# A change to a kernel

A Trainium2 kernel in Tile for eight cores. Each change is traced through the code before it is run; then its result is given, and at the end why.

## The inputs

From the reference program:

~~~python
kernel_name = 'mk_seq_preln_d2_jaxref_r8_393f93'
~~~

The reference program's inputs, by name, type and shape, before any split over the cores:

~~~text
L0_attn_x: bfloat16 [16, 512, 128]
L0_attn_w_dw: bfloat16 [128, 3]
L0_attn_w_pw: bfloat16 [128, 128]
L0_attn_w_qkv: bfloat16 [384, 128]
L0_attn_w_o: bfloat16 [128, 128]
L0_attn_w_gate: bfloat16 [128, 128]
L0_attn_b_gate: bfloat16 [128]
L0_attn_ln_g: bfloat16 [128]
L0_attn_ln_b: bfloat16 [128]
L0_attn_w_moe_gate: bfloat16 [4, 128]
L0_attn_w1: bfloat16 [4, 512, 128]
L0_attn_b1: bfloat16 [4, 512]
L0_attn_w2: bfloat16 [4, 128, 512]
L0_attn_b2: bfloat16 [4, 128]
L0_ffn_gate_w: bfloat16 [8, 128]
L0_ffn_expert_w1: bfloat16 [8, 128, 256]
L0_ffn_expert_w2: bfloat16 [8, 256, 128]
L0_ffn_ln_gamma: bfloat16 [128]
L0_ffn_ln_beta: bfloat16 [128]
L1_attn_Wq: bfloat16 [128, 128]
L1_attn_Wk: bfloat16 [128, 128]
L1_attn_Wv: bfloat16 [128, 128]
L1_ffn_wr: bfloat16 [128, 8]
L1_ffn_br: bfloat16 [8]
L1_ffn_w1: bfloat16 [8, 128, 512]
L1_ffn_b1: bfloat16 [8, 512]
L1_ffn_w2: bfloat16 [8, 512, 128]
L1_ffn_b2: bfloat16 [8, 128]
~~~

## The kernel

This version passes the check below.

~~~python
import numpy as np
from contextlib import ExitStack
from concourse import mybir
BF = mybir.dt.bfloat16
F16 = mybir.dt.float16
F32 = mybir.dt.float32
AF = mybir.ActivationFunctionType
OP = mybir.AluOpType
AX = mybir.AxisListType
D = 128
NB = 2
T = 512
NC = 4
H = 16
PTG = (7,)
WARM = 8
ORDER = "a0 w b0 a1 q0 c0 p k M0 M2 b1 q1 d0 M1 M3 c1 d1 l e0 R0 e1 R1 X0 X1 g0 g1 S0 S1 Y0 Y1"
def input_shard_spec():
    return {"L0_attn_x": (("core_a", "core_b", "hbm"), None, None)}
def _consts():
    ca, cb, c32 = {}, {}, {}
    p = np.arange(128)
    ca["ident"] = np.eye(128)
    ca["rot"] = np.zeros((128, 128))
    for i in range(64):
        ca["rot"][2 * i + 1, 2 * i] = -1.0
        ca["rot"][2 * i, 2 * i + 1] = 1.0
    ca["sel0"] = (p[:, None] == 0) * np.ones((1, 128))
    inv = (1.0 / 10000.0 ** (np.arange(0, 8, 2, dtype=np.float32) / np.float32(8))).astype(np.float32)
    theta = (np.arange(T, dtype=np.float32)[None, :] * inv[(p % 8) // 2][:, None]).astype(np.float32)
    cb["cos"] = np.cos(theta.astype(np.float64))
    cb["sin"] = np.sin(theta.astype(np.float64))
    cb["mask64"] = ((p % 64)[:, None] <= np.arange(64)[None, :])
    cb["bd"] = (p[:, None] // 8 == np.arange(144)[None, :] // 9)
    cb["upper"] = (p[:, None] < p[None, :])
    c32["ident32"] = np.eye(128)
    c32["center"] = np.eye(128) - 1.0 / 128.0
    c32["slotp"] = p[:, None] + 128.0 * np.arange(8)[None, :]
    c32["hm"] = ((p % 32)[:, None] // 8 == np.arange(4)[None, :])
    c32["ebase"] = np.broadcast_to(128.0 * np.arange(8)[None, :], (128, 8))
    c32["rev"] = np.broadcast_to(8.0 - np.arange(8)[None, :], (128, 8))
    return ca, cb, c32
def kernel(tc, ins, outs):
    nc = tc.nc
    with ExitStack() as es:
        final = build(tc, ins, es)
        gather(tc, es, final, outs[0])
def gather(tc, es, final, out):
    nc = tc.nc
    pool = es.enter_context(tc.sbuf_pool(name="gat", bufs=1))
    o = out.rearrange("(r b) (p c) d -> b p r c d", b=NB, c=NC)
    every = [pool.tile([128, 8, 2 * D], BF, name=f"every{k}") for k in range(4)]
    with tc.collective(replica_groups=[list(range(8))], shared_outs=[e[:] for e in every], sems=4) as cc:
        for k in range(4):
            cc.remote_dma_broadcast_einops(
                every[k][:], final[k // 2][k % 2][:].rearrange("p c d -> p (c d)"),
                remote_sem=cc.sems[k], repeat="R p f -> S p R f")
        for k in range(4):
            cc.wait_inc(cc.sems[k], 16, acquire=[every[k][:]])
            cs = slice(2 * (k % 2), 2 * (k % 2) + 2)
            for q in range(2):
                nc.sync.dma_start(out=o[k // 2, :, 4 * q:4 * q + 4, cs], in_=every[k][:, 4 * q:4 * q + 4].rearrange("p r (c d) -> p r c d", d=D))
def build(tc, ins, es, dbg=None):
    nc = tc.nc
    V, S, G, P = nc.vector, nc.scalar, nc.gpsimd, nc.tensor
    wp = es.enter_context(tc.sbuf_pool(name="wp", bufs=1))
    ps = es.enter_context(tc.psum_pool(name="ps", bufs=2))
    cur = [0]
    def sm(dt=F32, n=512):
        return ps.tile([128, n], dt, name="sm%d" % cur[0], bufs=4)
    cnt = [0]
    def sb(shape, dt, name):
        cnt[0] += 1
        return wp.tile(shape, dt, name=f"{name}_{cnt[0]}")
    NBUF = {"k1": 9, "k2": 6, "hid": 4, "PT": 1, "m2": 4, "xs": 4, "qm": 1, "state": 1}
    def sh(shape, dt, name):
        return wp.tile(shape, dt, name=name + "_%d" % cur[0], bufs=NBUF[name])
    def k1(shape, dt=F16):
        n = int(np.prod(shape[1:]))
        v = sh([128, 576], dt, "k1")[:, :n]
        if len(shape) == 3:
            v = v.rearrange("p (a b) -> p a b", b=shape[2])
        elif len(shape) == 4:
            v = v.rearrange("p (a b c) -> p a b c", b=shape[2], c=shape[3])
        return v
    def k2(shape):
        t = sh([128, NC, D], F32, "k2")
        return t if len(shape) == 3 else t[:].rearrange("p a b -> p (a b)")
    xin = []
    for b in range(NB):
        cur[0] = b
        xin.append(k1([128, NC, D], BF))
    ca, cb, c32 = _consts()
    nhalf = sb([128, 4], F32, "nhalf")
    V.memset(nhalf[:], -0.5)
    def cload(dct, dt, npdt, name):
        offs, n = {}, 0
        for k, v in dct.items():
            offs[k] = (n, v.shape[1])
            n += v.shape[1]
        arr = np.concatenate([np.asarray(v, dtype=np.float64) for v in dct.values()], axis=1).astype(npdt)
        t = sb([128, n], dt, name)
        nc.sync.dma_start(out=t[:], in_=nc.inline_tensor(arr, name=name)[:, :])
        return {k: t[:, o:o + w] for k, (o, w) in offs.items()}
    wnat = sb([128, 7, D], BF, "wnat")
    wdw = sb([128, 3], BF, "wdw")
    rows = sb([14, D], BF, "rows")
    b1n = sb([4, 512], BF, "b1n")
    RB, RG, RE, RR, RB2, RC2 = 0, 512, 640, 768, 776, 1288
    row1 = sb([128, 1288 + 1024], BF, "row1")
    gb1 = sb([128, 512], BF, "gb1")
    e8 = sb([128, 1024], F16, "e8")
    iota = sb([128, 1024], F16, "iota")
    ones = sb([128, 128], F16, "ones")
    frac = sb([128, 512], F16, "frac")
    ld = nc.sync.dma_start
    V.memset(row1[:], 0.0)
    V.memset(ones[:], 1.0)
    V.memset(frac[:], 1.0 / 128.0)
    G.memset(gb1[:], 0.0)
    G.iota(iota[:], pattern=[[1, 1024]], base=0, channel_multiplier=0, allow_small_or_imprecise_dtypes=True)
    G.memset(e8[:], 0.0)
    warm = ps.tile([128, 512], F32, name="sm0", bufs=4)
    for i in range(WARM):
        P.matmul(warm[:], ones[:], frac[:], start=True, stop=True)
    for b in range(NB):
        ld(out=xin[b][:], in_=ins["L0_attn_x"][b].rearrange("(p c) d -> p c d", c=NC))
    k16 = cload(ca, F16, np.float16, "ca")
    k32 = cload(c32, F32, np.float32, "c32")
    ld(out=wnat[:, 0], in_=ins["L0_attn_w_pw"][:, :])
    ld(out=wdw[:], in_=ins["L0_attn_w_dw"][:, :])
    ld(out=wnat[:, 1:4], in_=ins["L0_attn_w_qkv"].rearrange("(k p) d -> p k d", p=128))
    k16.update(cload(cb, F16, np.float16, "cb"))
    wr = sb([128, 8], BF, "wr")
    ld(out=wr[:], in_=ins["L1_ffn_wr"][:, :])
    ld(out=wnat[:, 4], in_=ins["L0_attn_w_gate"][:, :])
    ld(out=wnat[:, 5], in_=ins["L0_attn_w_o"][:, :])
    ld(out=rows[0:1], in_=ins["L0_attn_ln_g"][:].unsqueeze(0))
    ld(out=rows[1:2], in_=ins["L0_attn_ln_b"][:].unsqueeze(0))
    ld(out=rows[2:6], in_=ins["L0_attn_w_moe_gate"][:, :])
    ld(out=rows[6:14], in_=ins["L0_ffn_gate_w"][:, :])
    ld(out=row1[0:1, RB:RB + 512].rearrange("p (c d) -> p c d", d=D), in_=ins["L0_attn_b_gate"][:].unsqueeze(0).unsqueeze(1).broadcast_to([1, 4, 128]))
    ld(out=b1n[:], in_=ins["L0_attn_b1"][:, :])
    cur[0] = 0
    w1n = sh([128, 4, 512], BF, "hid")
    ld(out=w1n[:], in_=ins["L0_attn_w1"].rearrange("e (p f) d -> p e (f d)", f=4))
    cur[0] = 1
    w2n = sh([128, 4, 512], BF, "hid")
    ld(out=w2n[:], in_=ins["L0_attn_w2"].rearrange("e p f -> p e f"))
    ld(out=row1[0:1, RB2:RB2 + 512], in_=ins["L0_attn_b2"].rearrange("e d -> (e d)").unsqueeze(0))
    ld(out=row1[0:1, RG:RG + 128], in_=ins["L0_ffn_ln_gamma"][:].unsqueeze(0))
    ld(out=row1[0:1, RE:RE + 128], in_=ins["L0_ffn_ln_beta"][:].unsqueeze(0))
    ld(out=row1[0:1, RR:RR + 8], in_=ins["L1_ffn_br"][:].unsqueeze(0))
    fw1 = sb([128, 8, 256], BF, "fw1")
    ld(out=fw1[:], in_=ins["L0_ffn_expert_w1"].rearrange("e p h -> p e h"))
    fw2 = sb([128, 8, 256], BF, "fw2")
    ld(out=fw2[:], in_=ins["L0_ffn_expert_w2"].rearrange("e (p f) d -> p e (f d)", f=2))
    wqk = sb([128, 2, D], BF, "wqk")
    ld(out=wqk[:, 0], in_=ins["L1_attn_Wq"][:, :])
    ld(out=wqk[:, 1], in_=ins["L1_attn_Wk"][:, :])
    ld(out=wnat[:, 6], in_=ins["L1_attn_Wv"][:, :])
    gw1 = sb([128, 8, 512], BF, "gw1")
    ld(out=gw1[:], in_=ins["L1_ffn_w1"].rearrange("e p f -> p e f"))
    gw2 = sb([128, 8, 512], BF, "gw2")
    ld(out=gw2[:], in_=ins["L1_ffn_w2"].rearrange("e (p f) d -> p e (f d)", f=4))
    ld(out=row1[0:1, RC2:RC2 + 1024], in_=ins["L1_ffn_b2"].rearrange("e d -> (e d)").unsqueeze(0))
    ld(out=gb1[0:8], in_=ins["L1_ffn_b1"][:, :])
    ident = k16["ident"]
    ident32 = k32["ident32"]
    eidx = sb([128, 32], F16, "eidx")
    identb = sb([128, 128], BF, "identb")
    sel0 = sb([128, 128], BF, "sel0")
    wdw32 = sb([128, 3], F32, "wdw32")
    wconv = sb([128, 3, D], BF, "wconv")
    def prep_conv():
        V.tensor_copy(out=identb[:], in_=ident)
        V.tensor_copy(out=wdw32[:], in_=wdw[:])
        pt = sm(BF, 1024)
        P.transpose(pt[:, 0:128], wnat[:, 0], identb[:])
        for j in range(3):
            V.tensor_scalar(wconv[:, j], pt[:, 0:128], wdw32[:, j:j + 1], None, op0=OP.mult)
        V.tensor_copy(out=sel0[:], in_=k16["sel0"])
    wT = sb([128, 6, D], BF, "wT")
    colw = sb([128, 32], F32, "colw")
    wmg = sb([128, 4], BF, "wmg")
    def prep_w():
        pt = sm(BF, 1024)
        for i in range(1, 6):
            P.transpose(pt[:, i * 128 - 128:i * 128], wnat[:, i], identb[:])
        S.activation(wT[:, 0:4], pt[:, 0:512].rearrange("p (a b) -> p a b", b=128), AF.Copy)
        S.activation(wT[:, 4], pt[:, 384:512], AF.Copy, scale=-1.0)
        S.activation(wT[:, 5], pt[:, 512:640], AF.Copy, scale=0.5)
    def late_consts():
        V.tensor_copy(out=eidx[:].rearrange("p (c e) -> p c e", e=8), in_=iota[:, 0:8].unsqueeze(1).broadcast_to([128, NC, 8]))
        V.tensor_copy(out=e8[0:8].rearrange("p (e i) -> p e i", i=128), in_=ident[0:8, 0:8].unsqueeze(2).broadcast_to([8, 8, 128]))
    def prep_cols():
        pt = sm(BF, 1024)
        P.transpose(pt[:, 0:14], rows[:], identb[0:14, 0:14])
        for f in range(4):
            P.transpose(pt[:, 16 + 4 * f:20 + 4 * f], b1n[:].rearrange("e (p f) -> e f p", f=4)[:, f], identb[0:4, 0:4])
        V.tensor_copy(out=colw[:, 0:14], in_=pt[:, 0:14])
        V.tensor_copy(out=colw[:, 16:32], in_=pt[:, 16:32])
        V.tensor_copy(out=wmg[:], in_=pt[:, 2:6])
    def ln_stats(src, b, tag):
        st = sb([128, NC, 6], F32, "st" + tag)
        mv = sb([128, NC, 2], F32, "mv" + tag)
        for c in range(NC):
            V.bn_stats(st[:, c], src[:, c])
        for c in range(NC):
            V.bn_aggr(mv[:, c], st[:, c])
        return mv
    def rsqrt(mv, tag, pre=None, eps=1e-5):
        ve = sb([128, NC], F32, "ve" + tag)
        V.tensor_scalar(ve[:], mv[:, :, 1] if pre is None else pre[:], eps, None, op0=OP.add)
        rs = sb([128, NC], F32, "rs" + tag)
        G.tensor_tensor(rs[:], ve[:], nhalf[:], op=OP.pow)
        return rs
    def c4(t):
        return t.rearrange("p (c d) -> p c d", d=128)
    X1, X2, X3, X4 = {}, {}, {}, {}
    st = [dict() for _ in range(NB)]
    junk = sb([128, 4], F16, "junk")
    def stage_a(b):
        s = st[b]
        mv = ln_stats(xin[b], b, "a")
        rs = rsqrt(mv, "a")
        a32 = k2([128, NC, D])
        for c in range(NC):
            V.tensor_scalar(a32[:, c], xin[b][:, c], mv[:, c, 0:1], rs[:, c:c + 1], op0=OP.subtract, op1=OP.mult)
        p = sm()
        for c in range(NC):
            P.transpose(p[:, c * 128:(c + 1) * 128], a32[:, c], ident32)
        if b == 0:
            prep_conv()
        aT = k1([128, 2 + T], F16)
        V.memset(aT[:, 0:2], 0.0)
        S.activation(aT[:, 2:2 + T].rearrange("d (p c) -> d c p", c=NC), c4(p[:]), AF.Copy)
        px = sm()
        P.matmul(px[:], ident, aT[:, 2:2 + T], start=True, stop=False)
        for j in range(3):
            P.matmul(px[:], wconv[:, j], aT[:, j:j + T], start=False, stop=(j == 2))
        x1T = k1([128, 1 + T], F16)
        S.activation(x1T[:, 1:], px[:], AF.Copy)
        V.tensor_copy(out=x1T[:, 0:1], in_=x1T[:, 1:2])
        py = sm()
        for c in range(NC):
            for j in range(3):
                P.matmul(py[:, c * 128:(c + 1) * 128], aT[:, c + j:c + j + 509:4], wconv[:, j], start=(j == 0), stop=(j == 2))
        x1 = k2([128, NC, D])
        V.tensor_tensor(x1[:], a32[:], c4(py[:]), op=OP.add)
        s["x1"], s["x1T"] = x1, x1T
        xx = k2([128, NC, D])
        G.tensor_tensor(xx[:], xin[b][:], x1[:], op=OP.add)
        s["xx"] = xx
    def stage_b(b):
        s = st[b]
        x1T = s["x1T"]
        for nm, wi in (("q", 0), ("k", 1)):
            p = sm()
            P.matmul(p[:], wT[:, wi], x1T[:, 1:], start=True, stop=True)
            r = k1([128, T], F16)
            S.activation(r[:], p[:], AF.Copy)
            u = k1([128, T], F16)
            w = k1([128, T], F16)
            V.tensor_tensor(u[:], r[:], k16["cos"], op=OP.mult)
            V.tensor_tensor(w[:], r[:], k16["sin"], op=OP.mult)
            pr = sm()
            P.matmul(pr[:], ident, u[:], start=True, stop=False)
            P.matmul(pr[:], k16["rot"], w[:], start=False, stop=False)
            P.matmul(pr[:], ones[:], frac[:], start=False, stop=True)
            e = k2([128, T])
            S.activation(e[:], pr[:], AF.Exp, bias=-1.0)
            phi = k1([128, T], F16)
            V.scalar_tensor_tensor(phi[:], e[:], 1.0, pr[:], op0=OP.min, op1=OP.max)
            s[nm] = phi
        pv = sm()
        for c in range(NC):
            P.matmul(pv[:, c * 128:(c + 1) * 128], x1T[:, 1 + c * 128:1 + (c + 1) * 128], wT[:, 2], start=True, stop=True)
        v9 = []
        for r in range(2):
            v = k1([128, NC, H, 9], F16)
            G.memset(v[:], 0.0)
            sl = slice(64 * r, 64 * r + 64)
            G.memset(v[sl, :, :, 8:9], 1.0)
            S.activation(v[sl, :, :, 0:8], pv[sl].rearrange("p (c h d) -> p c h d", c=NC, d=8), AF.Copy)
            v9.append(v)
        s["v9"] = v9
        pk = sm(F16, 1024)
        for c in range(NC):
            P.transpose(pk[:, c * 128:(c + 1) * 128], s["k"][:, c * 128:(c + 1) * 128], ident)
        kT = k1([128, NC, D], F16)
        S.activation(kT[:], c4(pk[:, :T]), AF.Copy)
        s["kT"] = kT
        qm = sh([128, 8, 4, 64], F16, "qm")
        for j in range(4):
            V.tensor_scalar(qm[:, :, j, :], s["q"][:].rearrange("p (s q) -> p s q", q=64), k32["hm"][:, j:j + 1], None, op0=OP.mult)
        s["qm"] = qm
    w1T = sb([128, 16, D], BF, "w1T")
    w2T = sb([128, 16, D], BF, "w2T")
    def c_state(b):
        s = st[b]
        kT, v9 = s["kT"], s["v9"]
        state = sh([128, 7, 144], F16, "state")
        for g0 in range(0, 7, 3):
            n = min(3, 7 - g0)
            pst = sm()
            for i in range(n):
                sub = g0 + i + 1
                terms = [(c, r) for c in range(NC) for r in range(2) if 2 * c + r < sub]
                for k, (c, r) in enumerate(terms):
                    P.matmul(pst[:, i * 144:(i + 1) * 144], kT[:, c], v9[r][:, c].rearrange("p h m -> p (h m)"),
                             start=(k == 0), stop=(k == len(terms) - 1))
            V.tensor_tensor(state[:, g0:g0 + n], pst[:, :n * 144].rearrange("p (i m) -> p i m", m=144),
                            k16["bd"].unsqueeze(1).broadcast_to([128, n, 144]), op=OP.mult)
        s["state"] = state
        s["at"] = sb([128, NC, D], F16, "at")
    def c_scores(b, half):
            s = st[b]
            qm = s["qm"]
            pm = []
            tiles = [sm() for _ in range(4)]
            for pp in range(2):
                for r in range(2):
                    sub = half * 4 + pp * 2 + r
                    for g in range(4):
                        P.matmul(tiles[g][64 * r:64 * r + 64, pp * 256:pp * 256 + 256],
                                 s["k"][32 * g:32 * g + 32, sub * 64:(sub + 1) * 64],
                                 qm[32 * g:32 * g + 32, sub].rearrange("p j q -> p (j q)"), start=True, stop=True)
            mk = k16["mask64"].unsqueeze(1).broadcast_to([128, 8, 64])
            pm = [None] * 4
            for g in (0, 3, 2, 1):
                m = sh([128, 2, 4, 64], F16, "m2")
                mv = m[:].rearrange("p b c d -> p (b c) d")
                if g % 2 == 0:
                    V.tensor_tensor(mv, tiles[g][:].rearrange("p (a d) -> p a d", d=64), mk, op=OP.mult)
                else:
                    raw = k1([128, 8, 64], F16)
                    S.activation(raw[:], tiles[g][:].rearrange("p (a d) -> p a d", d=64), AF.Copy)
                    (V if g == 1 else G).tensor_tensor(mv, raw[:], mk, op=OP.mult)
                pm[g] = m
            s["pm"] = pm
    def c_out(b, half):
            s = st[b]
            v9, pm, state, at = s["v9"], s["pm"], s["state"], s["at"]
            po = sm()
            av = [None, None]
            for r in range(2):
                sl = slice(64 * r, 64 * r + 64)
                mm = []
                for pp in (1, 0):
                    c = half * 2 + pp
                    sub = 2 * c + r
                    if sub > 0:
                        mm.append((po[sl, pp * 144:pp * 144 + 144], s["q"][:, sub * 64:(sub + 1) * 64], state[:, sub - 1]))
                av[r] = mm
            for g in (0, 2, 1, 3):
                for r in range(2):
                    sl = slice(64 * r, 64 * r + 64)
                    for pp in range(2):
                        for j in range(4):
                            h = 4 * g + j
                            av[r].append((po[sl, pp * 144 + h * 9:pp * 144 + h * 9 + 9], pm[g][:, pp, j], v9[r][:, half * 2 + pp, h]))
            n0 = [len(a) - 32 for a in av]
            for lo in range(-1, 4):
                for r in range(2):
                    part = av[r][:n0[r]] if lo < 0 else av[r][n0[r] + 8 * lo:n0[r] + 8 * lo + 8]
                    for k, (o_, l_, r_) in enumerate(part):
                        P.matmul(o_, l_, r_, start=(lo < 0 and k == 0), stop=(lo == 3 and k == 7))
            pov = po[:, :288].rearrange("p (c h m) -> p c h m", c=2, m=9)
            den = sb([128, 2, H], F32, "den")
            V.tensor_scalar(den[:], pov[:, :, :, 8], 1e-6, None, op0=OP.add)
            V.reciprocal(den[:], den[:])
            V.tensor_tensor(at[:, half * 2:half * 2 + 2].rearrange("p c (h m) -> p c h m", m=8), pov[:, :, :, 0:8],
                            den[:].unsqueeze(3).broadcast_to([128, 2, H, 8]), op=OP.mult)
    def stage_c(b):
        c_state(b)
        for h in range(2):
            c_scores(b, h)
            c_out(b, h)
    def stage_C():
        def go(f, b, *a):
            cur[0] = b
            with nc.named_scope("c%d" % b):
                f(b, *a)
        with tc.manual_schedule(engines={mybir.EngineType.PE}):
            go(c_state, 0)
            prep_moe(0)
            go(c_scores, 0, 0)
            go(c_state, 1)
            prep_moe(1)
            go(c_scores, 1, 0)
            go(c_out, 0, 0)
            prep_moe(2)
            go(c_scores, 0, 1)
            go(c_out, 1, 0)
            prep_moe(3)
            go(c_scores, 1, 1)
            go(c_out, 0, 1)
            go(c_out, 1, 1)
    def stage_q(b):
        s = st[b]
        x1T = s["x1T"]
        pg = sm()
        for c in range(NC):
            o = pg[:, c * 128:(c + 1) * 128]
            P.matmul(o, x1T[:, 1 + c:c + 510:4], wT[:, 3], start=(c == 0), stop=False)
            P.matmul(o, x1T[:, c:c + 509:4], wT[:, 4], start=False, stop=False)
        P.matmul(pg[:], sel0[:], row1[:, RB:RB + 512], start=False, stop=True)
        th = k1([128, NC, D], F16)
        S.activation(th[:], c4(pg[:]), AF.Tanh, scale=0.5)
        s["th"] = th
    def stage_d(b):
        s = st[b]
        th = s["th"]
        p = sm(F16, 1024)
        for c in range(NC):
            P.transpose(p[:, c * 128:(c + 1) * 128], s["at"][:, c], ident)
        atT = k1([128, T], F16)
        S.activation(atT[:], p[:, :T], AF.Copy)
        po = sm()
        for c in range(NC):
            P.matmul(po[:, c * 128:(c + 1) * 128], atT[:, c:c + 509:4], wT[:, 5], start=True, stop=True)
        ga = k2([128, NC, D])
        V.scalar_tensor_tensor(ga[:], th[:], 1.0, c4(po[:]), op0=OP.add, op1=OP.mult)
        x2 = k2([128, NC, D])
        V.tensor_tensor(x2[:], s["x1"][:], ga[:], op=OP.add)
        G.tensor_tensor(s["xx"][:], s["xx"][:], ga[:], op=OP.add)
        mv = ln_stats(x2, b, "d")
        rs = rsqrt(mv, "d")
        z = k1([128, NC, D], F16)
        for c in range(NC):
            V.tensor_scalar(z[:, c], x2[:, c], mv[:, c, 0:1], rs[:, c:c + 1], op0=OP.subtract, op1=OP.mult)
        p = sm(F16, 1024)
        for c in range(NC):
            P.transpose(p[:, c * 128:(c + 1) * 128], z[:, c], ident)
        hT = k1([128, T], F16)
        S.activation(hT[:], p[:, :T], AF.Identity, scale=colw[:, 0:1], bias=colw[:, 1:2])
        s["hT"] = hT
        pw = sm()
        for c in range(NC):
            P.matmul(pw[:, c * 4:c * 4 + 4], hT[:, c * 128:(c + 1) * 128], wmg[:], start=True, stop=True)
        lg = pw[:, :16].rearrange("p (c e) -> p c e", e=4)
        mx = sb([128, NC], F32, "mx")
        V.tensor_reduce(mx[:], lg, axis=AX.X, op=OP.max)
        ex = sb([128, NC, 4], F32, "ex")
        V.tensor_tensor(ex[:], lg, mx[:].unsqueeze(2).broadcast_to([128, NC, 4]), op=OP.subtract)
        gwt = sb([128, NC, 4], F32, "gwt")
        exp_tanh(gwt, ex, [128, NC, 4])
        sm_ = sb([128, NC], F32, "smx")
        V.tensor_reduce(sm_[:], gwt[:], axis=AX.X, op=OP.add)
        V.reciprocal(sm_[:], sm_[:])
        V.tensor_tensor(gwt[:], gwt[:], sm_[:].unsqueeze(2).broadcast_to([128, NC, 4]), op=OP.mult)
        s["gw"] = gwt
    def exp_tanh(out, x, shape):
        t = sb(shape, F32, "tx")
        S.activation(t[:], x[:], AF.Tanh, scale=0.5)
        dn = sb(shape, F32, "dn")
        V.tensor_scalar(dn[:], t[:], -1.0, 1.0, op0=OP.mult, op1=OP.add)
        V.reciprocal(dn[:], dn[:])
        V.scalar_tensor_tensor(out[:], t[:], 1.0, dn[:], op0=OP.add, op1=OP.mult)
    def prep_moe(part):
        src, hf = part // 2, part % 2
        dst = (w1T, w2T)[src]
        p = sm(BF, 1024)
        for i in range(8):
            k = hf * 8 + i
            a = w1n[:, k // 4, (k % 4) * 128:(k % 4) * 128 + 128] if src == 0 else w2n[:, k // 4, k % 4:k % 4 + 509:4]
            P.transpose(p[:, i * 128:(i + 1) * 128], a, identb[:])
        S.activation(dst[:, hf * 8:hf * 8 + 8], p[:].rearrange("p (a b) -> p a b", b=128), AF.Copy)
    def stage_e(b):
        s = st[b]
        hT = s["hT"]
        x = sb([128, NC, D], F32, "X1")
        for e in range(4):
            hid = sh([128, 4, T], F16, "hid")
            for f in range(4):
                p = sm()
                P.matmul(p[:], w1T[:, e * 4 + f], hT[:], start=True, stop=True)
                S.activation(hid[:, f], p[:], AF.Silu, bias=colw[:, 16 + 4 * f + e:17 + 4 * f + e])
            p = sm()
            for c in range(NC):
                for f in range(4):
                    P.matmul(p[:, c * 128:(c + 1) * 128], hid[:, f, c * 128:(c + 1) * 128], w2T[:, e * 4 + f], start=(c == 0 and f == 0), stop=False)
            P.matmul(p[:], sel0[:], row1[:, RB2 + e * 128:RB2 + e * 128 + 128].unsqueeze(1).broadcast_to([128, NC, 128]), start=False, stop=True)
            for c in range(NC):
                V.scalar_tensor_tensor(x[:, c], p[:, c * 128:(c + 1) * 128], s["gw"][:, c, e:e + 1],
                                       s["xx"][:, c] if e == 0 else x[:, c], op0=OP.mult, op1=OP.add)
        X1[b] = x
        if b == NB - 1:
            preload(hid[:, 3, 0:4], AF.Gelu)
    def preload(src, fn):
        S.activation(junk[:], src, fn)
    gwc = sb([128, 2, 8], F32, "gwc")
    gB = sb([128, 264], F32, "gB")
    MT = sb([128, D], F16, "MT")
    wvT = sb([128, D], BF, "wvT")
    def prep_late():
        wr32 = sb([128, 8], F32, "wr32")
        V.tensor_copy(out=wr32[:], in_=wr[:])
        p = sm()
        P.matmul(p[:, 0:8], k32["center"], colw[:, 6:14], start=True, stop=True)
        P.matmul(p[:, 8:16], k32["center"], wr32[:], start=True, stop=True)
        V.tensor_copy(out=gwc[:], in_=p[:, :16].rearrange("p (a e) -> p a e", e=8))
        p = sm()
        P.matmul(p[:, 0:264], sel0[:], row1[:, RG:RG + 264], start=True, stop=True)
        V.tensor_copy(out=gB[:], in_=p[:, :264])
        p = sm()
        P.matmul(p[:, 0:128], wqk[:, 0], wqk[:, 1], start=True, stop=True)
        V.tensor_copy(out=MT[:], in_=p[:, :128])
        p = sm(BF, 1024)
        P.transpose(p[:, :128], wnat[:, 6], identb[:])
        V.tensor_copy(out=wvT[:], in_=p[:, :128])
    def route(b, X, li):
        s = st[b]
        tg = "r%d" % li
        mv = ln_stats(X, b, tg)
        rs = rsqrt(mv, tg)
        z = k1([128, NC, D], F16)
        p = sm()
        for c in range(NC):
            P.transpose(p[:, c * 128:(c + 1) * 128], X[:, c], ident32)
        XT = k2([128, T])
        S.activation(XT[:], p[:], AF.Copy)
        pl = sm()
        for c in range(NC):
            P.matmul(pl[:, c * 8:(c + 1) * 8], XT[:, c * 128:(c + 1) * 128], gwc[:, li], start=True, stop=True)
        plv = pl[:, :32].rearrange("p (c e) -> p c e", e=8)
        bc = lambda t: t[:].unsqueeze(2).broadcast_to([128, NC, 8])
        kb = lambda n: k32[n].unsqueeze(1).broadcast_to([128, NC, 8])
        key = plv
        if li == 1:
            sd = sb([128, NC], F32, "sd")
            brs = sb([128, NC, 8], F32, "brs")
            V.scalar_tensor_tensor(sd[:], mv[:, :, 1], 1e-5, rs[:], op0=OP.add, op1=OP.mult)
            V.tensor_tensor(brs[:], bc(sd), gB[:, 256:264].unsqueeze(1).broadcast_to([128, NC, 8]), op=OP.mult)
            lg = sb([128, NC, 8], F32, "lg")
            V.tensor_tensor(lg[:], plv, brs[:], op=OP.add)
            key = lg[:]
        nm = sb([128, NC], F32, "nm")
        V.scalar_tensor_tensor(nm[:], mv[:, :, 0], -1.0, rs[:], op0=OP.mult, op1=OP.mult)
        for c in range(NC):
            G.tensor_scalar(z[:, c], X[:, c], rs[:, c:c + 1], nm[:, c:c + 1], op0=OP.mult, op1=OP.add)
        mx = sb([128, NC], F32, "mx")
        V.tensor_reduce(mx[:], key, axis=AX.X, op=OP.max)
        eq = sb([128, NC, 8], F32, "eq")
        V.tensor_tensor(eq[:], key, bc(mx), op=OP.is_ge)
        V.tensor_tensor(eq[:], eq[:], kb("rev"), op=OP.mult)
        mw = sb([128, NC], F32, "mw")
        V.tensor_reduce(mw[:], eq[:], axis=AX.X, op=OP.max)
        oh = sb([128, NC, 8], F16, "oh")
        V.tensor_tensor(oh[:], eq[:], bc(mw), op=OP.is_equal)
        ohf = oh[:].rearrange("p c e -> p (c e)")
        pr = sm()
        P.matmul(pr[:, 0:32], ones[:], eidx[:], start=True, stop=False)
        P.matmul(pr[:, 0:32], k16["upper"], ohf, start=False, stop=False)
        for d in range(1, NC):
            P.matmul(pr[:, d * 8:32], ones[:], ohf[:, 0:32 - d * 8], start=False, stop=(d == NC - 1))
        rk = sb([128, NC, 8], F32, "rk")
        V.tensor_tensor(rk[:], pr[:, :32].rearrange("p (c e) -> p c e", e=8), oh[:], op=OP.mult)
        slot = sb([128, NC], F32, "slot")
        V.tensor_reduce(slot[:], rk[:], axis=AX.X, op=OP.add)
        s16 = sb([128, NC], F16, "s16")
        G.tensor_copy(out=s16[:], in_=slot[:])
        sc = None
        if li == 0:
            df = sb([128, NC, 8], F32, "df")
            V.tensor_tensor(df[:], plv, bc(mx), op=OP.subtract)
            G.tensor_tensor(df[:], df[:], bc(rs), op=OP.mult)
            ex = sb([128, NC, 8], F32, "exl")
            exp_tanh(ex, df, [128, NC, 8])
            ssum = sb([128, NC], F32, "ssum")
            V.tensor_reduce(ssum[:], ex[:], axis=AX.X, op=OP.add)
            V.tensor_scalar(ssum[:], ssum[:], 1e-8, 1.0, op0=OP.mult, op1=OP.add)
            sc = sb([128, NC], F32, "sc")
            V.scalar_tensor_tensor(sc[:], ssum[:], 1e-5, ssum[:], op0=OP.mult, op1=OP.mult)
        return z, (slot, s16), sc
    def dispatch(z, slot):
        Pm = [sh([128, 2, 1024], F16, "hid") for _ in range(2)]
        slot, s16 = slot
        for c in range(NC):
            V.tensor_scalar(Pm[c // 2][:, c % 2], iota[:], slot[:, c:c + 1], None, op0=OP.is_equal)
        pb = sm()
        for c in range(NC):
            P.matmul(pb[:, c * 128:(c + 1) * 128], s16[:, c:c + 1].broadcast_to([128, 128]), ident, start=True, stop=True)
        sB = k1([128, T], F16)
        S.activation(sB[:], pb[:], AF.Copy)
        px = [sm(), sm()]
        for c in range(NC):
            for hf in range(2):
                P.matmul(px[hf][:], z[:, c], Pm[c // 2][:, c % 2, hf * 512:(hf + 1) * 512], start=(c == 0), stop=(c == NC - 1))
        xs = [sh([128, 512], F16, "xs") for _ in range(2)]
        S.activation(xs[0][:], px[0][:], AF.Copy)
        S.activation(xs[1][:], px[1][:], AF.Copy)
        PT = sh([128, 8, T], F16, "PT")
        for e in range(8):
            (G if e in PTG else V).tensor_scalar(PT[:, e], sB[:], k32["slotp"][:, e:e + 1], None, op0=OP.is_equal)
        return xs, PT
    def expert(xs, w1, w2, nf, bias, pre):
        hid = [sh([128, 2, 1024], F16, "hid") for _ in range(nf // 2)]
        y = [sh([128, 4, D], F16, "xs") for _ in range(2)]
        for hf in range(2):
            es_ = range(4 * hf, 4 * hf + 4)
            for f in range(nf):
                p = sm()
                for e in es_:
                    P.matmul(p[:, (e % 4) * 128:(e % 4 + 1) * 128], w1[:, e, f:f + nf * 127 + 1:nf], xs[e // 4][:, (e % 4) * 128:(e % 4) * 128 + 128], start=(e % 4 == 0 or not bias), stop=not bias)
                if bias:
                    P.matmul(p[:], gb1[:, f:f + nf * 127 + 1:nf], e8[:, hf * 512:(hf + 1) * 512], start=False, stop=True)
                S.activation(hid[f // 2][:, f % 2, hf * 512:(hf + 1) * 512], p[:], AF.Gelu)
        if pre is not None:
            preload(hid[-1][:, 1, 1020:1024], pre)
        for hf in range(2):
            es_ = range(4 * hf, 4 * hf + 4)
            py = sm()
            for e in es_:
                for f in range(nf):
                    P.matmul(py[:, (e % 4) * 128:(e % 4 + 1) * 128], hid[f // 2][:, f % 2, e * 128:(e + 1) * 128], w2[:, e, f * 128:(f + 1) * 128],
                             start=(f == 0 and (e % 4 == 0 or not bias)), stop=(f == nf - 1 and not bias))
            if bias:
                P.matmul(py[:], sel0[:], row1[:, RC2 + hf * 512:RC2 + (hf + 1) * 512], start=False, stop=True)
            pv = py[:].rearrange("p (e d) -> p e d", d=128)
            if hf == 0:
                S.activation(y[0][:], pv, AF.Copy)
            else:
                V.tensor_copy(out=y[1][:], in_=pv)
        return y
    def combine(y, PT):
        po = sm()
        for hf in range(2):
            for c in range(NC):
                for e in range(4 * hf, 4 * hf + 4):
                    P.matmul(po[:, c * 128:(c + 1) * 128], PT[:, e, c * 128:(c + 1) * 128], y[hf][:, e % 4], start=(c == 0 and e == 0), stop=(c == NC - 1 and e == 7))
        return po
    def stage_R(b):
        st[b]["rf"] = route(b, X1[b], 0)
    def stage_X(b):
        z, slot, sc = st[b]["rf"]
        xb = k2([128, NC, D])
        G.tensor_tensor(xb[:], X1[b][:], gB[:, 128:256].unsqueeze(1).broadcast_to([128, NC, D]), op=OP.add)
        xs, PT = dispatch(z, slot)
        y = expert(xs, fw1, fw2, 2, False, AF.Exp if b == NB - 1 else None)
        po = combine(y, PT)
        o = k2([128, NC, D])
        mv = ln_stats(c4(po[:]), b, "f")
        ve = sb([128, NC], F32, "vef")
        V.tensor_tensor(ve[:], mv[:, :, 1], sc[:], op=OP.add)
        rs = sb([128, NC], F32, "rsf")
        G.tensor_tensor(rs[:], ve[:], nhalf[:], op=OP.pow)
        x = k2([128, NC, D])
        for c in range(NC):
            V.scalar_tensor_tensor(o[:, c], po[:, c * 128:(c + 1) * 128], mv[:, c, 0:1], gB[:, 0:128], op0=OP.subtract, op1=OP.mult)
        for c in range(NC):
            V.scalar_tensor_tensor(x[:, c], o[:, c], rs[:, c:c + 1], xb[:, c], op0=OP.mult, op1=OP.add)
        X2[b] = x
    def stage_g(b):
        X = X2[b]
        mv = ln_stats(X, b, "g")
        rs = rsqrt(mv, "g")
        z = k1([128, NC, D], F16)
        for c in range(NC):
            V.tensor_scalar(z[:, c], X[:, c], mv[:, c, 0:1], rs[:, c:c + 1], op0=OP.subtract, op1=OP.mult)
        p = sm(F16, 1024)
        for c in range(NC):
            P.transpose(p[:, c * 128:(c + 1) * 128], z[:, c], ident)
        zT = k1([128, T], F16)
        S.activation(zT[:], p[:, :T], AF.Copy)
        pg = sm()
        P.matmul(pg[:], MT[:], zT[:], start=True, stop=True)
        gT = k1([128, T], F16)
        S.activation(gT[:], pg[:], AF.Copy)
        pv = sm()
        for c in range(NC):
            P.matmul(pv[:, c * 128:(c + 1) * 128], zT[:, c * 128:(c + 1) * 128], wvT[:], start=True, stop=True)
        v = k1([128, NC, 132], F16)
        G.memset(v[:, :, 128:129], float(np.sqrt(128.0)))
        S.activation(v[:, :, 0:128], c4(pv[:]), AF.Copy)
        nmx = sb([128, NC], BF, "nmx")
        pr = sh([128, NC, T], F16, "qm")
        for c in range(NC):
            pl = sm()
            P.matmul(pl[:], gT[:, c * 128:(c + 1) * 128], zT[:], start=True, stop=True)
            V.tensor_reduce(nmx[:, c:c + 1], pl[:], axis=AX.X, op=OP.max, negate=True)
        for m in range(NC):
            pl = sm()
            P.matmul(pl[:], zT[:, m * 128:(m + 1) * 128], gT[:], start=True, stop=False)
            for c in range(NC):
                P.matmul(pl[:, c * 128:(c + 1) * 128], nmx[:, c:c + 1].broadcast_to([128, 128]), identb[:], start=False, stop=(c == NC - 1))
            S.activation(pr[:, m], pl[:], AF.Exp)
        if b == NB - 1:
            preload(pr[:, NC - 1, 0:4], AF.Gelu)
        x = k2([128, NC, D])
        sme = sb([128, NC], F32, "sme")
        pav = [sm(), sm()]
        for c in range(NC):
            o = pav[c // 2][:, (c % 2) * 129:(c % 2) * 129 + 129]
            for m in range(NC):
                P.matmul(o, pr[:, m, c * 128:(c + 1) * 128], v[:, m, 0:129], start=(m == 0), stop=(m == NC - 1))
            V.reciprocal(sme[:, c:c + 1], o[:, 128:129])
            V.scalar_tensor_tensor(x[:, c], o[:, 0:128], sme[:, c:c + 1], X[:, c], op0=OP.mult, op1=OP.add)
        X3[b] = x
    def stage_S(b):
        st[b]["rh"] = route(b, X3[b], 1)
    def stage_Y(b):
        z, slot, _ = st[b]["rh"]
        xs, PT = dispatch(z, slot)
        y = expert(xs, gw1, gw2, 4, True, None)
        po = combine(y, PT)
        X4[b] = []
        for hf in range(2):
            x = sb([128, 2, D], BF, "X4")
            V.tensor_tensor(x[:], X3[b][:, 2 * hf:2 * hf + 2], c4(po[:])[:, 2 * hf:2 * hf + 2], op=OP.add)
            X4[b].append(x)
    fn = dict(c=stage_c, M=prep_moe, q=stage_q, a=stage_a, b=stage_b, d=stage_d, e=stage_e, R=stage_R, X=stage_X, g=stage_g, S=stage_S, Y=stage_Y)
    pre = dict(C=stage_C, w=prep_w, k=late_consts, l=prep_late, p=prep_cols)
    with tc.block(schedule_with_timeline_sim=True):
        for it in ORDER.split():
            with nc.named_scope(it):
                if len(it) == 1:
                    cur[0] = 0
                    pre[it]()
                else:
                    cur[0] = int(it[1]) % 2
                    fn[it[0]](int(it[1]))
    return X4
~~~

## The check

Each version is built for the chip and then run in the instruction-level simulator with its race detector on. The run must end, and the outputs must be finite and agree with the reference within bounds. A version can fail by a data race, a semaphore race, a deadlock, NaN or inf, wrong values, a read of memory that it has not written, or a refusal by the build. The simulator fills memory that was never written with NaN and refuses most reads of bytes that still belong to an earlier tile. Tile gives a tile its slot at its first write; tiles of one tag take their slots in the order in which the code first writes them, while other ready work may be reordered; a deadlock over slots is found when the kernel is built.

## Change 1, to the kernel above

~~~diff
--- before.py
+++ after.py
@@ -12,6 +12,8 @@
 T = 512
 NC = 4
 H = 16
+CAP = 128
+REDO = 128
 PTG = (7,)
 WARM = 8
 ORDER = "a0 w b0 a1 q0 c0 p k M0 M2 b1 q1 d0 M1 M3 c1 d1 l e0 R0 e1 R1 X0 X1 g0 g1 S0 S1 Y0 Y1"
@@ -69,7 +71,14 @@
     def sm(dt=F32, n=512):
         return ps.tile([128, n], dt, name="sm%d" % cur[0], bufs=4)
     cnt = [0]
+    cache = {}
+    shared = [None]
     def sb(shape, dt, name):
+        if shared[0] is not None:
+            key = (shared[0], name, str(dt), tuple(shape))
+            if key not in cache:
+                cache[key] = wp.tile(shape, dt, name=f"{name}_s{len(cache)}")
+            return cache[key]
         cnt[0] += 1
         return wp.tile(shape, dt, name=f"{name}_{cnt[0]}")
     NBUF = {"k1": 9, "k2": 6, "hid": 4, "PT": 1, "m2": 4, "xs": 4, "qm": 1, "state": 1}
@@ -112,7 +121,7 @@
     e8 = sb([128, 1024], F16, "e8")
     iota = sb([128, 1024], F16, "iota")
     ones = sb([128, 128], F16, "ones")
-    frac = sb([128, 512], F16, "frac")
+    frac = sb([128, 1], F16, "frac")
     ld = nc.sync.dma_start
     V.memset(row1[:], 0.0)
     V.memset(ones[:], 1.0)
@@ -122,7 +131,7 @@
     G.memset(e8[:], 0.0)
     warm = ps.tile([128, 512], F32, name="sm0", bufs=4)
     for i in range(WARM):
-        P.matmul(warm[:], ones[:], frac[:], start=True, stop=True)
+        P.matmul(warm[:], ones[:], frac[:].broadcast_to([128, 512]), start=True, stop=True)
     for b in range(NB):
         ld(out=xin[b][:], in_=ins["L0_attn_x"][b].rearrange("(p c) d -> p c d", c=NC))
     k16 = cload(ca, F16, np.float16, "ca")
@@ -267,7 +276,7 @@
             pr = sm()
             P.matmul(pr[:], ident, u[:], start=True, stop=False)
             P.matmul(pr[:], k16["rot"], w[:], start=False, stop=False)
-            P.matmul(pr[:], ones[:], frac[:], start=False, stop=True)
+            P.matmul(pr[:], ones[:], frac[:].broadcast_to([128, 512]), start=False, stop=True)
             e = k2([128, T])
             S.activation(e[:], pr[:], AF.Exp, bias=-1.0)
             phi = k1([128, T], F16)
@@ -511,6 +520,13 @@
         P.transpose(p[:, :128], wnat[:, 6], identb[:])
         V.tensor_copy(out=wvT[:], in_=p[:, :128])
     def route(b, X, li):
+        if shared[0] is None:
+            shared[0] = "route%d" % b
+            r = route_(b, X, li)
+            shared[0] = None
+            return r
+        return route_(b, X, li)
+    def route_(b, X, li):
         s = st[b]
         tg = "r%d" % li
         mv = ln_stats(X, b, tg)
@@ -555,12 +571,18 @@
         P.matmul(pr[:, 0:32], k16["upper"], ohf, start=False, stop=False)
         for d in range(1, NC):
             P.matmul(pr[:, d * 8:32], ones[:], ohf[:, 0:32 - d * 8], start=False, stop=(d == NC - 1))
+        for d in range(NC):
+            P.matmul(pr[:, 32:40], ones[:], ohf[:, d * 8:d * 8 + 8], start=(d == 0), stop=(d == NC - 1))
         rk = sb([128, NC, 8], F32, "rk")
         V.tensor_tensor(rk[:], pr[:, :32].rearrange("p (c e) -> p c e", e=8), oh[:], op=OP.mult)
         slot = sb([128, NC], F32, "slot")
         V.tensor_reduce(slot[:], rk[:], axis=AX.X, op=OP.add)
         s16 = sb([128, NC], F16, "s16")
         G.tensor_copy(out=s16[:], in_=slot[:])
+        peak = sb([128, 1], F32, "peak%d" % li)
+        V.tensor_reduce(peak[:], pr[:, 32:40], axis=AX.X, op=OP.max)
+        s["peak%d" % li] = peak
+        s["oh%d" % li] = oh
         sc = None
         if li == 0:
             df = sb([128, NC, 8], F32, "df")
@@ -571,7 +593,7 @@
             ssum = sb([128, NC], F32, "ssum")
             V.tensor_reduce(ssum[:], ex[:], axis=AX.X, op=OP.add)
             V.tensor_scalar(ssum[:], ssum[:], 1e-8, 1.0, op0=OP.mult, op1=OP.add)
-            sc = sb([128, NC], F32, "sc")
+            sc = sb([128, NC], F32, "sc%d" % b)
             V.scalar_tensor_tensor(sc[:], ssum[:], 1e-5, ssum[:], op0=OP.mult, op1=OP.mult)
         return z, (slot, s16), sc
     def dispatch(z, slot):
@@ -635,11 +657,13 @@
         st[b]["rf"] = route(b, X1[b], 0)
     def stage_X(b):
         z, slot, sc = st[b]["rf"]
-        xb = k2([128, NC, D])
-        G.tensor_tensor(xb[:], X1[b][:], gB[:, 128:256].unsqueeze(1).broadcast_to([128, NC, D]), op=OP.add)
         xs, PT = dispatch(z, slot)
         y = expert(xs, fw1, fw2, 2, False, AF.Exp if b == NB - 1 else None)
         po = combine(y, PT)
+        norm_out(b, po, sc)
+    def norm_out(b, po, sc):
+        xb = k2([128, NC, D])
+        G.tensor_tensor(xb[:], X1[b][:], gB[:, 128:256].unsqueeze(1).broadcast_to([128, NC, D]), op=OP.add)
         o = k2([128, NC, D])
         mv = ln_stats(c4(po[:]), b, "f")
         ve = sb([128, NC], F32, "vef")
@@ -705,11 +729,56 @@
         xs, PT = dispatch(z, slot)
         y = expert(xs, gw1, gw2, 4, True, None)
         po = combine(y, PT)
-        X4[b] = []
+        X4[b] = [sb([128, 2, D], BF, "X4") for _ in range(2)]
+        final_add(b, po)
+        flag = sb([128, 1], mybir.dt.int32, "flag")
+        V.tensor_tensor(flag[:], st[b]["peak0"][:], st[b]["peak1"][:], op=OP.max)
+        E = mybir.EngineType
+        reg = nc.values_load(flag[0:1, 0:1], engines=(E.PE, E.Activation, E.DVE, E.Pool, E.SP), min_val=0, max_val=T,
+                             skip_runtime_bounds_check_because="a count of at most 512 tokens")
+        with tc.If(reg > REDO):
+            redo(b)
+    def final_add(b, po):
         for hf in range(2):
-            x = sb([128, 2, D], BF, "X4")
-            V.tensor_tensor(x[:], X3[b][:, 2 * hf:2 * hf + 2], c4(po[:])[:, 2 * hf:2 * hf + 2], op=OP.add)
-            X4[b].append(x)
+            V.tensor_tensor(X4[b][hf][:], X3[b][:, 2 * hf:2 * hf + 2], c4(po[:])[:, 2 * hf:2 * hf + 2], op=OP.add)
+    def rounds(b, X, li, w1, w2, nf, bias):
+        z, (slot, _), sc = route(b, X, li)
+        oh = st[b]["oh%d" % li]
+        t8 = sb([128, NC, 8], F32, "t8")
+        base = sb([128, NC], F32, "base")
+        rank = sb([128, NC], F32, "rank")
+        V.tensor_tensor(t8[:], oh[:], k32["ebase"].unsqueeze(1).broadcast_to([128, NC, 8]), op=OP.mult)
+        V.tensor_reduce(base[:], t8[:], axis=AX.X, op=OP.add)
+        V.tensor_tensor(rank[:], slot[:], base[:], op=OP.subtract)
+        acc = k2([128, NC, D])
+        for r in range(T // CAP):
+            rr = sb([128, NC], F32, "rr")
+            a0 = sb([128, NC], F32, "a0")
+            a1 = sb([128, NC], F32, "a1")
+            sl = sb([128, NC], F32, "sl")
+            s16 = sb([128, NC], F16, "sl16")
+            V.tensor_scalar(rr[:], rank[:], -float(CAP * r), None, op0=OP.add)
+            V.tensor_scalar(a0[:], rr[:], 0.0, 4096.0, op0=OP.is_lt, op1=OP.mult)
+            V.tensor_scalar(a1[:], rr[:], float(CAP), 4096.0, op0=OP.is_ge, op1=OP.mult)
+            V.tensor_tensor(sl[:], rr[:], base[:], op=OP.add)
+            V.tensor_tensor(a0[:], a0[:], a1[:], op=OP.add)
+            V.tensor_tensor(sl[:], sl[:], a0[:], op=OP.max)
+            V.tensor_copy(out=s16[:], in_=sl[:])
+            xs, PT = dispatch(z, (sl, s16))
+            po = combine(expert(xs, w1, w2, nf, bias, None), PT)
+            if r == 0:
+                V.tensor_copy(out=acc[:], in_=c4(po[:]))
+            else:
+                V.tensor_tensor(acc[:], acc[:], c4(po[:]), op=OP.add)
+        return acc, sc
+    def redo(b):
+        shared[0] = "redo"
+        acc, sc = rounds(b, X1[b], 0, fw1, fw2, 2, False)
+        norm_out(b, acc[:].rearrange("p c d -> p (c d)"), sc)
+        stage_g(b)
+        acc, _ = rounds(b, X3[b], 1, gw1, gw2, 4, True)
+        final_add(b, acc[:].rearrange("p c d -> p (c d)"))
+        shared[0] = None
     fn = dict(c=stage_c, M=prep_moe, q=stage_q, a=stage_a, b=stage_b, d=stage_d, e=stage_e, R=stage_R, X=stage_X, g=stage_g, S=stage_S, Y=stage_Y)
     pre = dict(C=stage_C, w=prep_w, k=late_consts, l=prep_late, p=prep_cols)
     with tc.block(schedule_with_timeline_sim=True):
~~~

### Trace

1. Hunks in diff order.
 - Constants `CAP` and `REDO`, both 128.
 - `sb` gains a cache keyed by `(shared[0], name, dtype, shape)`.
 - `frac` shrinks to `[128, 1]` and is broadcast in the warm-up and in `stage_b`.
 - `route` wraps `route_` with key `"route%d" % b`.
 - A second matmul group goes into `pr[:, 32:40]`, then `peak` and the stored `oh`.
 - `sc` gets `b` in its name.
 - `xb` moves into `norm_out`, after `combine`.
 - `stage_Y` makes both `X4` tiles first, then calls `final_add`, builds `flag`, loads a register on five engines, and opens `tc.If(reg > REDO)` around `redo`.
 - New functions `rounds` and `redo` use tags k1, k2, hid, xs, PT, qm and sm.

2. `frac[:].broadcast_to([128, 512])`. `V.memset(frac[:], 1.0 / 128.0)` still writes the single column before use. The moving operand then has free step 0, count 512; partitions come from dim 0 with step one row. The product is 128 * 1/128 = 1 in all 512 columns, as before. The output is one fp32 bank. Legal, and the value is unchanged.

3. Does the second group in `pr` spoil the first? The first runs eidx with start, `upper`, then d=1,2,3, writing columns 0:32 and ending with stop. The new one starts at d=0 on columns 32:40. The Trainium skill's PSUM page says a starting matmul clears bits over the whole bank on its quadrants but leaves data. The first group has had its last add when d=0 is issued in code order, and matmuls complete in program order, so columns 0:32 keep their sums. All operands of both groups rest on the same `oh` or earlier tiles, so nothing makes the later group ready ahead of the tail of the first. d=0 uses ohf[:,0:8], d=3 uses ohf[:,24:32]; column 32+e holds the count of expert e, on every partition. The readers `rk` and `peak` come through Tile's dependency on that tile.

4. Does sharing tiles in `route_` overwrite something still needed? For b=0 the key is "route0" for li=0 and li=1. Names without li: nm, mx, eq, mw, oh, rk, slot, s16. `st[0]["rf"]` holds slot and s16 until `stage_X(0)`. ORDER puts R0, X0, g0, S0 in that sequence, so li=1 rewrites slot after dispatch li=0 was traced, and Tile adds the write-after-read dependency. The stats carry "r0" or "r1", `peak` carries li, and `sc` is made in li=0 only. `z` is a k1 tile, outside the cache. b=1 has another key. `stage_d`'s own `ex`, `tx`, `dn` are made with `shared[0]` None. No lost value.

5. `xb` after `combine`. `X1[b]` is an uncached tile, and `gB` is long written. The k2 order becomes XT, xb, o, x: live at once at most xb, o, x, inside six slots. This moves a write later and shortens a lifetime; slots cannot run short here.

6. `flag`: both inputs are fp32 `[128,1]` in SBUF, output int32, op max; counts up to 512 are exact. Each of `peak0` and `peak1` was written in R and S for that b before Y. Partition 0 is loaded on five engines, after the DVE write by Tile's semaphores. The comparison form matches the runtime `If` form. A different `flag` tile is made for each b since `shared[0]` is None.

7. Is the branch taken? The unchanged dispatch has 128 slots per expert, and the earlier version agrees with the reference, which suggests peaks of at most 128; then the skipped path leaves `X4` from the first `final_add`. The taken path must be built anyway, so slots are followed through it, and values in case it runs.

8. `redo` slots for b=0, cur 0. Earlier k2 tile X3[0] has its last outside read in `final_add`. Inside: XT, then acc alone live through four rounds; then `norm_out` holds acc, xb, o, x: four of six. Then X2 with the new X3, then XT and acc. k1: z plus one sB per round; `stage_g` z, zT, gT, v: under nine. hid: two Pm and one hid (li=0) or two (li=1): four of four. Round r=1 Pm waits for the round 0 matmuls into px, all earlier in code. xs: two xs and two y: four. PT has one slot; round 1's first PT write waits for round 0's `combine`, which needs only round 0 work. Round 3 repeats that. PSUM sm0: route holds pl and pr with p gone; dispatch pb and two px; expert one, po one; `stage_g` two pav and pl. Four suffice. cur-1 tiles, such as `st[1]["rh"]` z, live across If(0) but use other tags. Nothing inside needs a release that happens only after the block. No cycle.

9. `redo` values. slot = 128e + rank, base = 128e through `ebase`, so rank is right. r=0: rr=rank; rank 130 gives a1=4096 and sl=4096, matching no iota or slotp entry. r=1: rr=2, sl=128e+2, chosen; rank 5 gives rr=-123, a0=4096. r=3 covers 384 to 511. 4096 and 0..1023 are exact in fp16. Empty slots with bias have zero PT rows. acc is an SBUF view accepted by `c4`, by bn_stats, and by `final_add`. Correct if it runs.

10. Cached "redo" tiles span two Ifs. Each If writes str0, slot, t8 and the rest before reading them, so no read depends on the other branch having run. How the builder releases a tile spanning two If blocks is not in the printed lines.

11. Space, bytes per partition, small tiles rounded to 32.
 - Tagged: k1 20736, k2 24576, hid 32768, PT 16384, m2 8192, xs 8192, qm 8192, state 4032: 123072.
 - Constants and weights with small frac: 55904. `every`: 16384. at 2048, X1 4096, X4 2048. Running total 203552.
 - Twelve stats sets of 192: 2304. den 512. stage_d 640. stage_g 128. Running total 207136.
 - route per b: 480 + 576 + 288 + 64 = 1408, twice 2816. flags 64. Running total 210016.
 - "redo": li=0 stats 192, common 480, peaks 64, exp part 608 with sc0 and sc1, rounds 352, norm 192, stage_g 256, li=1 stats 192 and 288: 2624.
 - Sum 212640. The skill's SBUF page gives 224 KiB less 16 KiB, about 208 KiB. It fits with about 200 to spare; the old version came to about 211744. This is the thinnest margin met.

12. Weighing. No certain fault appears. The main exposure is a build refusal, from the thin margin or from cached tiles living across two Ifs; a slot deadlock is the next. The riskiest new access is the rewrite of cached `slot` under key "route0", closed by ORDER having X0 ahead of S0. The forecast is that the version passes, probably with the branch untaken.

Verdict before the run: it passes the check (chance of passing: 73 in 100).

### Result

The version deadlocked.

~~~text
concourse.bass_interp.DeadlockException: Deadlock detected!
Tile k1_0_2404 (needed by I-2389, BassTileConditionalBlock from kernel.py::739) is waiting for a slot of tag 'k1_0' (without tag= or offset=, a tile's tag is its name) of pool 'wp' (bufs=9); only 1 of that tag's slots is held (by k1_0_100), but this control-flow block can't start until as many are free as its body uses.
If the tiles on a line above must be live at the same time, raise bufs= for their tag or give some of them another tag.
Core 0, ins I-4052, BassTileConditionalBlock from kernel.py::739 deadlocked waiting for instruction I-3112, InstBNStats from kernel.py::217 to complete in instruction I-4052
Core 0, ins I-4052, BassTileConditionalBlock from kernel.py::739 deadlocked waiting for instruction I-3087, InstReciprocal from kernel.py::722 to complete in instruction I-4052
Core 0, ins I-4052, BassTileConditionalBlock from kernel.py::739 deadlocked waiting for instruction I-3062, InstMatmult from kernel.py::711 to complete in instruction I-4052
Core 0, ins I-4052, BassTileConditionalBlock from kernel.py::739 deadlocked waiting for instruction I-2458, InstReciprocal from kernel.py::468 to complete in instruction I-4052
Core 0, ins I-4052, BassTileConditionalBlock from kernel.py::739 deadlocked waiting for instruction I-2735, InstTensorScalarPtr from kernel.py::603 to complete in instruction I-4052
Core 0, ins I-4052, BassTileConditionalBlock from kernel.py::739 deadlocked waiting for instruction I-2861, InstTensorScalarPtr from kernel.py::603 to complete in instruction I-4052
Core 0, ins I-4052, BassTileConditionalBlock from kernel.py::739 deadlocked waiting for instruction I-3012, InstTensorTensor from kernel.py::225 to complete in instruction I-4052
Core 0, ins I-4052, BassTileConditionalBlock from kernel.py::739 deadlocked waiting for instruction I-2987, InstTensorTensor from kernel.py::670 to complete in instruction I-4052
[cut]
~~~

## Trying a fix

The message says that the block at line 739 needs slots for its body's first `k1_0` tile, `k1_0_2404`, while one of nine is held by `k1_0_100`. `redo(0)` writes fourteen k1 tiles: two `z`, eight `sB` and four in `stage_g`; the body likely counts all nine slots. The holder is likely `xin[0]`: it is loaded before `tc.block` and read inside it, so its release falls after the block that contains the `If`. The change's `tc.If` set this off. The repair keeps such outer tiles out of the tags that the body fills. `xin[1]` does the same to `k1_1`, and `w1n` and `w2n` to the two `hid` tags. Own tags for them, with 8 and 3 slots left, preserve the slots actually available. The message's tail is cut.

~~~diff
--- before.py
+++ after.py
@@ -82,5 +82,5 @@
         cnt[0] += 1
         return wp.tile(shape, dt, name=f"{name}_{cnt[0]}")
-    NBUF = {"k1": 9, "k2": 6, "hid": 4, "PT": 1, "m2": 4, "xs": 4, "qm": 1, "state": 1}
+    NBUF = {"k1": 8, "k2": 6, "hid": 3, "PT": 1, "m2": 4, "xs": 4, "qm": 1, "state": 1}
     def sh(shape, dt, name):
         return wp.tile(shape, dt, name=name + "_%d" % cur[0], bufs=NBUF[name])
@@ -99,5 +99,5 @@
     for b in range(NB):
         cur[0] = b
-        xin.append(k1([128, NC, D], BF))
+        xin.append(sb([128, NC, D], BF, "xin"))
     ca, cb, c32 = _consts()
     nhalf = sb([128, 4], F32, "nhalf")
@@ -152,8 +152,8 @@
     ld(out=b1n[:], in_=ins["L0_attn_b1"][:, :])
     cur[0] = 0
-    w1n = sh([128, 4, 512], BF, "hid")
+    w1n = sb([128, 4, 512], BF, "w1n")
     ld(out=w1n[:], in_=ins["L0_attn_w1"].rearrange("e (p f) d -> p e (f d)", f=4))
     cur[0] = 1
-    w2n = sh([128, 4, 512], BF, "hid")
+    w2n = sb([128, 4, 512], BF, "w2n")
     ld(out=w2n[:], in_=ins["L0_attn_w2"].rearrange("e p f -> p e f"))
     ld(out=row1[0:1, RB2:RB2 + 512], in_=ins["L0_attn_b2"].rearrange("e d -> (e d)").unsqueeze(0))
~~~

No tile from before `tc.block` then holds a k1 or hid slot, so both bodies can find theirs free. Space falls by 256 bytes per partition: k1 loses 2304, `xin` adds 2048, hid is even. Eight k1 slots cover `q`, `k`, `kT`, two `v9`, `th` and two `raw`; three hid slots cover two `Pm` and one `hid` until `px` frees a mask. Cached "redo" tiles spanning both blocks remain the main risk. Chance of passing: 72 in 100.

The patched version passed the check.

The run confirms that with `xin`, `w1n` and `w2n` in tags of their own and eight k1 and three hid slots, the block can start; the patched version was not run on a chip. It cures the fault and keeps the whole change. It gives up no slot that the block could use, since those tiles kept their slots until its end in any case. No run tested the hid hunks alone. The message does not say which tile `k1_0_100` is, but the patch takes only `xin[0]` out of `k1_0`, and another holder would still hold one of the eight slots that the body fills.

## Why change 1 failed

The deciding rule comes from the message: the control-flow block "can't start until as many are free as its body uses". Tiles alive at one moment do not set that number. With a single slot held, a refusal means that the body counts all nine.

The passing run bears out the second half: a tile loaded before `tc.block` and read inside it keeps its slot until after the block, although the last reader of `xin[0]`, in `stage_a`, is long past by `Y0`. The block that contains the `If` cannot end before the `If` has run.

Before the change the same lines were safe because there was no `If`: ordinary rotation waits for one slot at a time and ran on what was left.

On a chip. The build stops while the instructions are being ordered, so no program exists and nothing reaches a chip.

The trace in hindsight. Step 8 went wrong. It counted tiles alive at one moment ("under nine") and concluded "Nothing inside needs a release that happens only after the block." It looked outside `redo` at `X3[0]` and at the cur-1 tiles, but never asked which earlier tile still held `k1_0`. The printed order shows that `xin` is filled before `with tc.block` and read in `stage_a` inside it.

The same step rightly found that `hid` reaches four of four at li=1, but it passed over `w1n`, which takes a `hid` slot before the block. Its "No cycle" falls with the count. Step 10 came near with its question about release but tied it to cached tiles across two Ifs, which did not stop the patched version. The thin margin of step 11 is not what the message reports. The patched version, which needs 256 bytes less by the same count, fits.

To carry over. When a change adds a `tc.If`, check for each tag that as many slots as the new tiles of its body use can be free at its start; for a body whose new tiles rotate through a whole tag, that is every slot. Look for outer tiles that still hold one, among them tiles filled before the enclosing `tc.block` but used inside it.
